# A change to a kernel

A Trainium2 kernel in raw Bass. Each change is traced through the code before it is run; then its result is given, and at the end why.

## The inputs

From the reference program:

~~~python
kernel_name = 'mk_macaron_d1_jaxref_r4_38c966'
~~~

The reference program's inputs, by name, type and shape:

~~~text
L0_attn_x: float32 [4, 512, 512]
L0_attn_w_in: float32 [2560, 512]
L0_attn_w_out: float32 [512, 512]
L0_ffn_switch_w: float32 [8, 262144]
L0_ffn_switch_b: float32 [8]
L0_ffn_w1: float32 [8, 32, 32]
L0_ffn_b1: float32 [8, 32]
L0_ffn_w2: float32 [8, 32, 32]
L0_ffn_b2: float32 [8, 32]
L0_ffn_w3: float32 [512, 512]
L0_ffn_b3: float32 [512]
~~~

## The kernel

This version passes the check below. Parts that the changes do not touch are left out, as marked.

~~~python
from contextlib import ExitStack
import concourse.bass as bass
from concourse import mybir
P = 128
ALU = mybir.AluOpType
ACT = mybir.ActivationFunctionType
AX = mybir.AxisListType
F32 = mybir.dt.float32
F32R = mybir.dt.float32r
BF16 = mybir.dt.bfloat16
B, S, D = 4, 512, 512
NT = S // P
KC = D // P
E, TOPK = 8, 2
HD = 32
HPC = P // HD
CHUNK = 64
ROLES = 5
GUARD = 1e-6
LN_EPS = 1e-5
RMS_EPS = 1.1920928955078125e-07
A_MIN, A_MAX = 0.6, 0.9995
TAKEN = -3e38
FB = HD + 1
RT = 2
RC = HD // RT
PAIR = 2
HALF = PAIR * HD
JOB_Q, JOB_A, JOB_V, JOB_K, JOB_G = range(ROLES)
IN_JOBS = ROLES * KC
H_JOBS = TOPK * KC
class Steps:
    def __init__(self, eng, sem):
        self.eng, self.sem, self.base, self.n = eng, sem, 0, 0
    def mark(self, ins):
        self.n += 1
        ins.then_inc(self.sem, 1)
        return self.base + self.n
    def wait(self, value):
        self.eng.wait_ge(self.sem, value)
    def do(self, ins):
        self.wait(self.mark(ins))
def macaron_kernel(nc, x, w_in, w_out, switch_w, switch_b, w1, b1, w2, b2, w3, b3, out):
    x2_dram = nc.dram_tensor("x2_dram", (B, S, D), F32).ap()
    with ExitStack() as ctx:
        def sb(name, shape, dt=F32, into=ctx):
            return into.enter_context(nc.sbuf_tensor(name, shape, dt))
        def sem(name):
            return ctx.enter_context(nc.semaphore(name))
# ... lines 50 to 157 left out
        def weights(of):
            return dict(sel=of[0:2], w1_hi=of[2], w1_lo=of[3], w2_hi=of[4], w2_lo=of[5])
# ... lines 160 to 167 left out
        def is_late(f):
            return isinstance(f, int) and f >= B
        def ffn_set(f):
            return (late1 if f % 2 else late0) if is_late(f) else ffn0
        def ffn_input(f):
            if isinstance(f, int) and f > B:
                return ((xa1, s_xa1, 16), (x1p, s_xa2, 16), (xa, s_xa, 16 * (B + 1)))[f - B - 1]
            if isinstance(f, int) and f == 0:
                return xa, s_x0, NT - 1
            return xa, s_xa, 16 * f
        def hid_set(f, c):
            return hid1 if is_late(f) and c % 2 else hid0
        banks = [ctx.enter_context(nc.psum_tensor(f"bank{i}", [P, 512], F32)) for i in range(8)]
# ... lines 181 to 187 left out
        SW_PARTS = [1, 1, 4, 4]
# ... lines 189 to 228 left out
        s_t2h = sem("s_t2h")
        s_t2a = sem("s_t2a")
        s_t2v = sem("s_t2v")
# ... lines 232 to 247 left out
        FIRST = ["O0", "O1", "O2", "O3", "W0", "W1", "W2", "W3"]
        ROW = ["A0", "A1", "O0", "O1", "O2", "O3", "A2", "W0", "W1", "W2", "W3", "A3"]
        row_base = len(FIRST)
        last_base = row_base + (B - 1) * len(ROW)
        late_base = last_base + NT
        def bank_of(job, name=None):
            return {"A2": t_bank[0], "last A2": t_bank[0], "last A3": t_bank[1]}.get(name, o_bank[job % 2])
        def job_first(name):
            return FIRST.index(name)
        def job_row(b, name):
            return b * len(ROW) + (row_base + ROW.index(name))
        def job_last(name):
            return last_base + int(name[1])
        def b2_of(f):
            if isinstance(f, int):
                return b2_col[:, f % B:f % B + 1]
            return b2_row[:]
        def job_ffn(f, name):
            if is_late(f):
                return job_late(f, name)
            return job_first(name) if isinstance(f, int) and f == 0 else job_row(f - 1, name)
        def job_late(f, name):
            n, r = int(name[1]), f - B
            if name[0] == "O":
                return late_base + (n if r == 0 else KC + 8 * (r - 1) + 2 * n + 1)
            return late_base + KC + (8 * r + 2 * n if r < B - 1 else 8 * (B - 1) + n)
        EVENTS = [(0, t, 0, B) for t in range(NT)]
        EVENTS += [(1, 0, 0, B - 1), (1, 1, 0, B - 1), (1, 0, B - 1, B), (1, 1, B - 1, B),
                   (1, 2, 0, B - 1), (1, 2, B - 1, B), (1, 3, 0, B - 1), (1, 3, B - 1, B)]
        def event(phase, t, whole):
            return 1 + max(n for n, (p, u, lo, hi) in enumerate(EVENTS) if (p, u) == (phase, t)
                           and (whole or lo == 0))
        def mm3(pe, res, a_hi, a_lo, b_hi, b_lo, start, stop):
            pe.matmul(res, a_hi, b_hi, start=start, stop=False)
            pe.matmul(res, a_hi, b_lo, start=False, stop=False)
            return pe.matmul(res, a_lo, b_hi, start=False, stop=stop)
# ... lines 284 to 286 left out
            def row_of(src, f):
                return src[f].rearrange("(t p) d -> p t d", p=P)
            def chunk_load(src, t, rows):
                dst = xa if t % 2 == 0 else x1p
                sp.dma_start(dst[:, 0:rows], src[0:rows, t * P:(t + 1) * P, :].rearrange("b p d -> p b d")
                             ).then_inc(s_xr[t % 2], 16)
            def first_load(t):
                sp.dma_start(first_chunk[t][:], x[:, t * P:(t + 1) * P, :].rearrange("b p d -> p b d")
                             ).then_inc(s_xc[t], 16)
            def weight_load(t):
                n = E * D // SW_PARTS[t]
                src = switch_w[:, t].rearrange("p d e c -> p (d e c)")
                dst = route_w[:, t].rearrange("p d e c -> p (d e c)")
                for i in range(SW_PARTS[t]):
                    sp.dma_start(dst[:, i * n:(i + 1) * n], src[:, i * n:(i + 1) * n]).then_inc(s_sw[t][i], 16)
# ... lines 302 to 319 left out
            def store_x2(b, t, src, job):
                sp.wait_ge(s_obf, job + 1)
                sp.dma_start(x2_dram[b, t * P:(t + 1) * P, :], src[:, t, :]).then_inc(s_x2, 16)
# ... lines 323 to 357 left out
        def _(pe):
            def route(phase):
                if phase == 1:
                    pe.wait_ge(s_obf, last_base + 1)
                for t in range(NT):
                    if phase == 0 and t == NT - 1:
                        for c in range(KC):
                            t1(0, c, None, False)
                    pe.wait_ge(s_rn, event(phase, t, True))
                    xn = xnw if t % 2 == 0 else xnr
                    for d in range(D // HD):
                        if d % (D // HD // SW_PARTS[t]) == 0:
                            pe.wait_ge(s_sw[t][d // (D // HD // SW_PARTS[t])], 16 * (phase + 1))
                        for j in range(RT):
                            tile = slice(j * B * RC, (j + 1) * B * RC)
                            mm = pe.matmul(o_bank[0][tile, 0:E * RC], xn[:, d * P:(d + 1) * P][:, tile],
                                           route_w[:, t, d, :, j * RC:(j + 1) * RC],
                                           start=(t == 0 and d == 0), stop=(t == NT - 1 and d == D // HD - 1))
                    mm.then_inc(s_rm, 1)
            def logits(phase):
                if phase == 1:
                    pe.wait_ge(s_obf, last_base + 2)
                pe.wait_ge(s_mix, phase + 1)
                pe.matmul(o_bank[1][:, 0:B * E], ones[:], lmix[:].rearrange("p b e -> p (b e)"),
                          start=True, stop=True).then_inc(s_lg, 1)
            def t1(f, c, after_row, after_ffn):
                if c == 0:
                    pe.wait_ge(s_xn, NT * (f + 1))
                if c >= 2:
                    pe.wait_ge(s_xtl, KC * f + c - 1)
                elif after_row is not None:
                    pe.wait_ge(s_mse if c == 0 else s_qn, KC * (after_row + 1))
                elif after_ffn:
                    pe.wait_ge(s_xtl, KC * f - 1 + c)
                for t in range(NT):
                    src = x1[:, t, c * P:(c + 1) * P] if isinstance(f, int) and f == 0 else (
                        xnw[:, t * D + c * P:t * D + (c + 1) * P])
                    tp = pe.transpose(t_bank[c % 2][:, t * P:(t + 1) * P], src, ident[:])
                tp.then_inc(s_t1, 1)
            def hidden(f, c, after_row, after_ffn):
                use = ffn_set(f)
                if c == 0:
                    pe.wait_ge(s_sel[0], f + 1)
                pe.wait_ge(s_t1e, KC * f + c + 1)
                pe.wait_ge(s_xtl, KC * f + c + 1)
                for k in range(PAIR):
                    j = PAIR * c + k
                    if j >= 4:
                        pe.wait_ge(s_gelu, H_JOBS * f + j - 3)
                    elif after_row is not None:
                        pe.wait_ge(s_ina, IN_JOBS * after_row + 17 + j)
                    elif after_ffn:
                        pe.wait_ge(s_gelu, H_JOBS * f - 3 + j)
                half = [slice(k * HALF, (k + 1) * HALF) for k in range(PAIR)]
                dst = [in_bank[(PAIR * c + k) % 4][:] for k in range(PAIR)]
                for k in range(PAIR):
                    pe.matmul(dst[k], use["w1_hi"][half[k], :], use["xt_hi"][half[k], c, :], start=True, stop=False)
                for k in range(PAIR):
                    pe.matmul(dst[k], use["w1_lo"][half[k], :], use["xt_hi"][half[k], c, :], start=False, stop=False)
                for k in range(PAIR):
                    pe.matmul(dst[k], use["w1_hi"][half[k], :], use["xt_lo"][half[k], c, :], start=False,
                              stop=True).then_inc(s_h, 1)
            def bank_free(job):
                pe.wait_ge(s_obf, job - 1)
            def experts_out(f, c, job, bank, first=False):
# ... lines 423 to 433 left out
                    mm = mm3(pe, bank[:], use["w2_hi"][:].rearrange("p j c -> p (j c)")[:, out_cols],
                             use["w2_lo"][:].rearrange("p j c -> p (j c)")[:, out_cols], hi[:, k, :],
                             lo[:, k, :], False, k == PAIR - 1)
                mm.then_inc(s_ob, 1)
            def project(t, bank, a_hi, a_lo, w_hi, w_lo, chunks=range(KC), chunk_wait=lambda k: None):
                tok = slice(t * P, (t + 1) * P)
                for k in chunks:
                    chunk_wait(k)
                    mm = mm3(pe, bank[:], a_hi[:, k, tok], a_lo[:, k, tok], w_hi[:, k, :], w_lo[:, k, :],
                             k == 0, k == KC - 1)
                if chunks[-1] == KC - 1:
                    mm.then_inc(s_ob, 1)
            def w3_tile(f, t, job, bank):
                use = ffn_set(f)
                def z_ready(k):
                    if t == 0:
                        pe.wait_ge(s_obf, job_ffn(f, f"O{k}") + 1)
                bank_free(job)
                project(t, bank, use["z_hi"], use["z_lo"], w3_hi, w3_lo, chunk_wait=z_ready)
            def out_tile(b, t, bank, chunks=range(KC)):
                if t == 0:
                    pe.wait_ge(s_yh, KC * b + chunks[-1] + 1)
                    pe.wait_ge(s_yl, KC * b + chunks[-1] + 1)
                project(t, bank, y_hi, y_lo, wo_hi, wo_lo, chunks)
            def t2(b, t):
                if t == 0:
                    pe.wait_ge(s_gelu, H_JOBS * (b + 1))
                pe.wait_ge(s_xn1, NT * b + t + 1)
                for c in range(KC):
                    tp = pe.transpose(in_bank[t][:, c * P:(c + 1) * P],
                                      xnw[:, t * D + c * P:t * D + (c + 1) * P], ident[:])
                tp.then_inc(s_t2, 1)
            def q_sums(b, c):
                pe.wait_ge(s_sq, KC * b + c + 1)
                if c >= 1:
                    pe.wait_ge(s_mse, KC * b + c)
                for t in range(NT):
                    mm = pe.matmul(t_bank[0][:, t * HPC:(t + 1) * HPC], q_sq[:, t * P:(t + 1) * P],
                                   head_of[:], start=True, stop=True)
                mm.then_inc(s_ms, 1)
            def q_scales(b, c):
                pe.wait_ge(s_rsw, KC * b + c + 1)
                if c >= 1:
                    pe.wait_ge(s_qn, KC * b + c)
                for t in range(NT):
                    mm = pe.transpose(t_bank[1][:, t * P:(t + 1) * P],
                                      rs_wide[:, t].rearrange("p j c -> p (j c)"), ident[:])
                mm.then_inc(s_rst, 1)
            def in_part(b, first):
                for c in range(KC):
                    if first:
                        pe.wait_ge(s_whi, c + 1)
                        pe.wait_ge(s_wlo, (1, 2, 4, 3)[c])
                    for r in range(ROLES):
                        j = ROLES * c + r
                        bank = in_bank[j % 4]
                        if j >= 4:
                            pe.wait_ge(s_ina, IN_JOBS * b + j - 3)
                        if j == 0:
                            pe.wait_ge(s_t2h, NT * (b + 1))
                            for k in range(KC):
                                pe.matmul(bank[:], win_hi[:, c, r, k, :], xh[:, k, :], start=(k == 0), stop=False)
                            pe.wait_ge(s_t2v, NT * (b + 1))
                            for k in range(KC):
                                pe.matmul(bank[:], win_hi[:, c, r, k, :], xl[:, k, :], start=False, stop=False)
                            pe.wait_ge(s_t2a, NT * (b + 1))
                        else:
                            for k in range(KC):
                                pe.matmul(bank[:], win_hi[:, c, r, k, :], xh[:, k, :], start=(k == 0), stop=False)
                                pe.matmul(bank[:], win_hi[:, c, r, k, :], xl[:, k, :], start=False, stop=False)
                                if k == 1 and r == JOB_A:
                                    q_sums(b, c)
                                if k == 1 and r == JOB_K:
                                    q_scales(b, c)
                        for k in range(KC):
                            mm = pe.matmul(bank[:], win_lo[:, c, r, k, :], xbf[:, k, :], start=False,
                                           stop=(k == KC - 1))
                        mm.then_inc(s_in, 1)
            def row_end(b):
                f = b + 1
                def do(name, chunks=range(KC)):
                    job, n = job_row(b, name), int(name[1])
                    bank = bank_of(row_base + ROW.index(name), name)
                    if name[0] == "O":
                        experts_out(f, n, job, bank)
                    elif name[0] == "W":
                        w3_tile(f, n, job, bank)
                    else:
                        if chunks[0] == 0 and bank in o_bank:
                            bank_free(job)
                        if isinstance(b, int) and b == 0 and name == "A0":
                            pe.wait_ge(s_woh, 1)
                            pe.wait_ge(s_wol, 1)
                        out_tile(b, n, bank, chunks)
                for c in range(KC):
                    t1(f, c, b, False)
                    if c < 2:
                        do(f"A{c}", range(KC - 1))
                hidden(f, 0, b, False)
                hidden(f, 1, b, False)
                for name in ("A0", "A1"):
                    do(name, range(KC - 1, KC))
                do("O0")
                hidden(f, 2, b, False)
                do("O1")
                hidden(f, 3, b, False)
                do("O2")
                do("A2", range(2))
                do("O3")
                do("A2", range(2, KC))
                for t in range(NT - 1):
                    do(f"W{t}")
                t2(f, 0)
                do("W3")
                t2(f, 1)
                do("A3", range(2))
                t2(f, 2)
                do("A3", range(2, KC))
                t2(f, 3)
            pe.wait_ge(s_pc, 1)
            route(0)
            logits(0)
            hidden(0, 0, None, False)
            hidden(0, 1, None, False)
            for c in range(KC):
                job = job_first(f"O{c}")
                experts_out(0, c, job, bank_of(job), c < 2)
                if c < 2:
                    hidden(0, c + 2, None, False)
            pe.wait_ge(s_w3h, 1)
            pe.wait_ge(s_w3l, 1)
            for t in range(NT):
                if t == 3:
                    t2(0, 0)
                job = job_first(f"W{t}")
                w3_tile(0, t, job, bank_of(job))
            for t in range(1, NT):
                t2(0, t)
            in_part(0, True)
            row_end(0)
            with pe.Fori(1, B - 1) as b:
                in_part(b, False)
                row_end(b)
            in_part(B - 1, False)
            for chunks in (range(KC - 1), range(KC - 1, KC)):
                for t in range(NT):
                    if chunks[0] == 0:
                        if t < 2:
                            bank_free(job_last(f"A{t}"))
                        else:
                            pe.wait_ge(s_mse if t == 2 else s_qn, KC * B)
                    out_tile(B - 1, t, bank_of(job_last(f"A{t}"), f"last A{t}"), chunks)
            route(1)
            pe.wait_ge(s_obf, late_base)
            for c in range(KC):
                t1(B, c, B - 1, False)
                if c == 1:
                    logits(1)
            hidden(B, 0, B - 1, False)
            hidden(B, 1, B - 1, False)
            for f in range(B, 2 * B):
                for c in range(KC):
                    if f > B:
                        job = job_late(f - 1, f"W{c}")
                        w3_tile(f - 1, c, job, bank_of(job))
                    job = job_late(f, f"O{c}")
                    experts_out(f, c, job, bank_of(job))
                    if c < 2:
                        hidden(f, c + 2, B - 1, f > B)
                    if f + 1 < 2 * B:
                        if c in (1, 2):
                            t1(f + 1, 2 * c - 2, None, True)
                            t1(f + 1, 2 * c - 1, None, True)
                        if c == 3:
                            hidden(f + 1, 0, None, True)
                            hidden(f + 1, 1, None, True)
            for t in range(NT):
                job = job_late(2 * B - 1, f"W{t}")
                w3_tile(2 * B - 1, t, job, bank_of(job))
        @block.scalar
        def _(act):
            def table_loads():
                for n, w in enumerate((w1, w2)):
                    act.dma_start(tab[n][:, 0:HD, :], w.partition_broadcast(HPC)).then_inc(s_small, 16)
                act.dma_start(tab[1][:, HD, :], b1.partition_broadcast(HPC)).then_inc(s_small, 16)
                act.dma_start(b2_tab[:], b2.partition_broadcast(HPC)).then_inc(s_small, 16)
                act.dma_start(b3_half[:], b3.partition_broadcast(P)).then_inc(s_small, 16)
                act.dma_start(sw_bias[:], switch_b.partition_broadcast(P)).then_inc(s_small, 16)
            def load_table(func):
                act.activation(table_out[:], two[:], func)
            def route_exp(phase):
                act.wait_ge(s_sh, phase + 1)
                act.activation(probs[:], lg[:], ACT.Exp).then_inc(s_exp, 1)
            def t1_out(f, c):
                use = ffn_set(f)
                act.wait_ge(s_t1, KC * f + c + 1)
                act.activation(use["xt_hi"][:, c, :], t_bank[c % 2][:], ACT.Copy).then_inc(s_t1e, 1)
            def gelu(f, c):
                if c == 0:
                    act.wait_ge(s_sel[1], f + 1)
                for k in range(TOPK):
                    act.wait_ge(s_h, H_JOBS * f + TOPK * c + k + 1)
                    if is_late(f) or not (isinstance(f, int) and f == 0 and c == 0):
                        bufs = 2 if is_late(f) else 1
                        act.wait_ge(s_hl, H_JOBS * f + TOPK * (c - bufs) + k + 1)
                    act.activation(hid_set(f, c)[0][:, k, :], in_bank[(TOPK * c + k) % 4][:], ACT.Gelu,
                                   bias=ffn_set(f)["sel"][1][:, HD:FB]).then_inc(s_gelu, 1)
            def hidden_hi(f, c, read_job):
                src, hi, _ = hid_set(f, c)
                if read_job is not None:
                    act.wait_ge(s_ob, read_job + 1)
                for k in range(TOPK):
                    act.wait_ge(s_gelu, H_JOBS * f + TOPK * c + k + 1)
                    act.activation(hi[:, k, :], src[:, k, :], ACT.Copy).then_inc(s_hh, 1)
            def z_out(f, c, job):
                act.wait_ge(s_ob, job_ffn(f, f"O{c}") + 1)
                use = ffn_set(f)
                act.activation(use["z_hi"][:, c, :], bank_of(job)[:], ACT.Identity,
                               bias=b2_of(f)).then_inc(s_zh, 1)
            def ffn(f, job, begun):
                t1_out(f, 0)
                t1_out(f, 1)
                begun()
                gelu(f, 0)
                t1_out(f, 2)
                gelu(f, 1)
                t1_out(f, 3)
                for c in range(KC):
                    z_out(f, c, job(f"O{c}"))
                    if c < 2:
                        gelu(f, c + 2)
            def t2_out(b):
                for t in range(NT):
                    act.wait_ge(s_t2, NT * b + t + 1)
                    src = in_bank[t][:].rearrange("p (c s) -> p c s", c=KC)
                    cols = slice(t * P, (t + 1) * P)
                    act.activation(xh[:, :, cols], src, ACT.Copy).then_inc(s_t2h, 1)
                    act.activation(xbf[:, :, cols], src, ACT.Copy).then_inc(s_t2a, 1)
            def y_out(b, c):
                act.wait_ge(s_y, KC * b + c + 1)
                act.activation(y_hi[:, c, :], yt[:], ACT.Copy).then_inc(s_yh, 1)
            def group(b, c):
                def bank(r):
                    act.wait_ge(s_in, IN_JOBS * b + ROLES * c + r + 1)
                    return in_bank[(ROLES * c + r) % 4][:]
                src = bank(JOB_Q)
                if c >= 1:
                    act.wait_ge(s_ms, KC * b + c)
                act.activation(q_sq[:], src, ACT.Square).then_inc(s_sq, 1)
                if c >= 1:
                    act.wait_ge(s_qm, KC * b + c)
                act.activation(qt[:], src, ACT.Copy).then_inc(s_ina, 1)
                act.wait_ge(s_ms, KC * b + c + 1)
                if c >= 1:
                    act.wait_ge(s_rs, KC * b + c)
                act.activation(ms[:], t_bank[0][:, 0:NT * HPC], ACT.Identity, scale=1.0 / HD,
                               bias=rms_eps[:]).then_inc(s_mse, 1)
                src = bank(JOB_A)
                act.activation(decay[:], src, ACT.Sigmoid, bias=two[:]).then_inc(s_ina, 1)
                src = bank(JOB_V)
                if c >= 1:
                    act.wait_ge(s_y, KC * b + c)
                    y_out(b, c - 1)
                act.activation(vt[:], src, ACT.Copy).then_inc(s_ina, 1)
                src = bank(JOB_K)
                act.activation(kt[:], src, ACT.Tanh).then_inc(s_ina, 1)
                src = bank(JOB_G)
                act.activation(gt[:], src, ACT.Sigmoid).then_inc(s_ina, 1)
            def attention(b):
                for c in range(KC):
                    group(b, c)
            def row_ffn(b):
                def begun():
                    y_out(b, KC - 1)
                    load_table(ACT.Gelu)
                ffn(b + 1, lambda name: row_base + ROW.index(name), begun)
                t2_out(b + 1)
                load_table(ACT.Sigmoid)
            def split_in(g):
                act.wait_ge(s_raw[2 + g], 16)
                act.activation(win_hi[:, g].rearrange("p r k n -> p (r k n)"), raw[:, (g + 2) % 3, :],
                               ACT.Copy).then_inc(s_whi, 1)
            def first_ffn():
                for c in range(KC):
                    t1_out(0, c)
                act.wait_ge(s_raw[0], 16)
                act.activation(w3_hi[:], w3_raw[:], ACT.Copy, scale=0.5).then_inc(s_w3h, 1)
                route_exp(0)
                gelu(0, 0)
                gelu(0, 1)
                split_in(0)
                for c in range(KC):
                    z_out(0, c, job_first(f"O{c}"))
                    if c < 2:
                        gelu(0, c + 2)
            table_loads()
            for t in range(1, NT):
                act.wait_ge(s_xc[t], 16)
                if t == 1:
                    act.wait_ge(s_rn, event(0, 0, True))
                act.activation(xa[:, t, :], first_chunk[t][:, 0, :], ACT.Copy).then_inc(s_x0, 1)
            act.wait_ge(s_small, 16 * 6)
            act.activation(b3_half[:], b3_half[:], ACT.Copy, scale=0.5).then_inc(s_b3, 1)
            act.wait_ge(s_pc, 1)
            first_ffn()
            for g in range(1, KC):
                split_in(g)
            t2_out(0)
            load_table(ACT.Sigmoid)
            act.wait_ge(s_raw[1], 16)
            act.activation(wo_hi[:], wo_raw[:], ACT.Copy).then_inc(s_woh, 1)
            act.wait_ge(s_wlo, 3)
            attention(0)
            row_ffn(0)
            with act.Fori(1, B - 1) as b:
                attention(b)
                row_ffn(b)
            attention(B - 1)
            y_out(B - 1, KC - 1)
            for c in range(KC):
                t1_out(B, c)
            route_exp(1)
            for c in range(2):
                gelu(B, c)
                hidden_hi(B, c, None)
            for f in range(B, 2 * B):
                for c in range(KC):
                    z_out(f, c, job_late(f, f"O{c}"))
                    if f + 1 < 2 * B:
                        if c in (1, 2):
                            t1_out(f + 1, 2 * c - 2)
                            t1_out(f + 1, 2 * c - 1)
                        if c == 3:
                            for n in range(2):
# ... lines 768 to 800 left out
            def route_rstd(n):
                _, t, lo, hi = EVENTS[n]
                pool.wait_ge(s_rv, n + 1)
                pool.tensor_tensor(rstd[:, lo:hi, t], mv[:, lo:hi, t, 1], neg_half[:, 0:hi - lo],
                                   ALU.pow).then_inc(s_rp, 1)
            def residual_bias(f, t):
                ap = ffn_input(f)[0][:, t, :]
                pool.wait_ge(s_xn, NT * f + t + 1)
                pool.tensor_tensor(ap, ap, b3_half[:], ALU.add).then_inc(s_xb, 1)
            def ln_rstd(b):
                for t in range(NT):
                    pool.wait_ge(s_v1, NT * b + t + 1)
                    pool.tensor_tensor(rstd1[:, t:t + 1], mv1[:, t, 1:2], neg_half[:, 0:1],
                                       ALU.pow).then_inc(s_p1, 1)
            def group(b, c):
                pool.wait_ge(s_mse, KC * b + c + 1)
                if c >= 1:
                    pool.wait_ge(s_rsw, KC * b + c)
                pool.tensor_tensor(rs[:], ms[:], neg_half[:], ALU.pow).then_inc(s_rs, 1)
                pool.wait_ge(s_rs, KC * b + c + 1)
                if c >= 1:
                    pool.wait_ge(s_rst, KC * b + c)
                pool.tensor_tensor(rs_wide[:].rearrange("p t j c -> p (t j) c"),
                                   rs[:].unsqueeze(2).to_broadcast([P, NT * HPC, HD]),
                                   ones[:, 0:1].unsqueeze(2).to_broadcast([P, NT * HPC, HD]),
                                   ALU.mult).then_inc(s_rsw, 1)
# ... lines 827 to 859 left out
        def _(ve):
            own = Steps(ve, s_ve)
            def route_event(n):
# ... lines 863 to 870 left out
                def src(b):
                    return x1[:, t, :] if lo > 0 else slot[:, b, :]
# ... lines 873 to 877 left out
                own.wait(m)
                ve.tensor_scalar(mv[:, lo:hi, t, 1], mv[:, lo:hi, t, 1], LN_EPS, None, ALU.add).then_inc(s_rv, 1)
                ve.wait_ge(s_rp, n + 1)
                if phase == 0:
# ... lines 882 to 891 left out
                def over_e(ap):
                    return ap.unsqueeze(2).to_broadcast([P, B, E])
# ... lines 894 to 919 left out
            def by_half(phase):
                own.do(ve.tensor_copy(pick_p[0:HALF], pick[0:HALF, :, 0, :]))
                own.do(ve.tensor_copy(pick_p[HALF:P], pick[HALF:P, :, 1, :]))
            def gate(phase):
                ve.wait_ge(s_exp, phase + 1)
                own.do(ve.tensor_reduce(red[:], probs[:], AX.X, ALU.add))
                own.do(ve.reciprocal(red[:], red[:]))
                own.do(ve.tensor_tensor(probs[:], probs[:], red[:].unsqueeze(2).to_broadcast([P, B, E]), ALU.mult))
                m = own.mark(ve.tensor_tensor(pick_g[:], pick_p[:], probs[:], ALU.mult))
                n = own.mark(ve.tensor_tensor(eq[:], pick[:, :, 0, :], pick[:, :, 1, :], ALU.add))
                own.wait(m)
                m = own.mark(ve.tensor_reduce(gate_p[:], pick_g[:], AX.X, ALU.add))
                own.wait(n)
                own.do(ve.tensor_tensor(eq[:], eq[:], probs[:], ALU.mult))
                own.do(ve.tensor_tensor(eq[:], eq[:], b2_tab[:].unsqueeze(1).to_broadcast([P, B, E]), ALU.mult))
                own.do(ve.tensor_reduce(b2_col[:], eq[:], AX.X, ALU.add))
                own.wait(m)
            def select(row, f, n):
                use = ffn_set(f)
                w_diag = use["w_diag"]
                if n == 0:
                    prod, out = use["prod"][:, :, 0:HD, :], use["sel"][0]
                    for k in range(TOPK):
                        m = own.mark(ve.tensor_tensor(
                            prod[:, k], tab[0][:, 0:HD, :],
                            pick[:, bass.ds(row, 1), k, :].to_broadcast([P, HD, E]), ALU.mult))
                    own.wait(m)
                    for k in range(TOPK):
                        m = own.mark(ve.tensor_reduce(out[:, k, :], prod[:, k], AX.X, ALU.add))
                    own.wait(m)
                    for k in range(TOPK):
                        m = own.mark(ve.tensor_tensor(
                            w_diag[:, k], out[:, k, :].unsqueeze(1).to_broadcast([P, PAIR, HD]),
                            pair_of[:].unsqueeze(2).to_broadcast([P, PAIR, HD]), ALU.mult))
                    own.wait(m)
                    full = w_diag[:].rearrange("p k j c -> p (k j c)")
                    hi, lo = use["w1_hi"][:], use["w1_lo"][:]
                else:
                    prod, out = use["prod"][:, 0], use["sel"][1]
                    own.do(ve.tensor_tensor(prod, tab[1][:], pick_p[:, bass.ds(row, 1), :].to_broadcast([P, FB, E]),
                                            ALU.mult))
                    own.do(ve.tensor_reduce(out[:], prod, AX.X, ALU.add))
                    own.do(ve.scalar_tensor_tensor(
                        out=w_diag[:, 0], in0=out[:, 0:HD].unsqueeze(1).to_broadcast([P, PAIR, HD]),
                        scalar=gate_p[:, bass.ds(row, 1)], in1=pair_of[:].unsqueeze(2).to_broadcast([P, PAIR, HD]),
                        op0=ALU.mult, op1=ALU.mult))
                    if is_late(f):
                        ve.wait_ge(s_pad, 2)
                    full = w_diag[:, 0].rearrange("p j c -> p (j c)")
                    hi, lo = use["w2_hi"][:, 1, :], use["w2_lo"][:, 1, :]
                    if not isinstance(f, int):
                        own.mark(ve.tensor_copy(b2_row[:], b2_col[:, bass.ds(row, 1)]))
                own.do(ve.tensor_copy(hi, full))
                ve.tensor_tensor(lo, full, hi, ALU.subtract).then_inc(s_sel[n], 1)
                ve.wait_ge(s_sel[n], f + 1)
            def normalise(f, row):
                src, *loaded = ffn_input(f)
                ve.wait_ge(*loaded)
                for t in range(NT):
                    ve.tensor_scalar(xnw[:, t * D:(t + 1) * D], src[:, t, :], mv[:, bass.ds(row, 1), t, 0],
                                     rstd[:, bass.ds(row, 1), t], ALU.subtract, ALU.mult).then_inc(s_xn, 1)
            def split_hidden(f, c, read_job):
                src, hi, lo = hid_set(f, c)
                for k in range(TOPK):
                    ve.wait_ge(s_gelu, H_JOBS * f + TOPK * c + k + 1)
                    if k == 0 and read_job is not None:
                        ve.wait_ge(s_ob, read_job + 1)
                    own.do(ve.tensor_copy(hi[:, k, :], src[:, k, :]))
                    ve.tensor_tensor(lo[:, k, :], src[:, k, :], hi[:, k, :], ALU.subtract).then_inc(s_hl, 1)
            def hidden_lo(f, c):
                src, hi, lo = hid_set(f, c)
                for k in range(TOPK):
                    ve.wait_ge(s_hh, H_JOBS * (f - B) + TOPK * c + k + 1)
                    ve.tensor_tensor(lo[:, k, :], src[:, k, :], hi[:, k, :], ALU.subtract).then_inc(s_hl, 1)
            def xt_split(f, c):
                ve.wait_ge(s_t1e, KC * f + c + 1)
                use = ffn_set(f)
                ve.tensor_tensor(use["xt_lo"][:, c, :], t_bank[c % 2][:], use["xt_hi"][:, c, :],
                                 ALU.subtract).then_inc(s_xtl, 1)
            def z_split(f, c, bank):
                use = ffn_set(f)
                ve.wait_ge(s_zh, KC * f + c + 1)
                ve.scalar_tensor_tensor(out=use["z_lo"][:, c, :], in0=bank[:], scalar=b2_of(f),
                                        in1=use["z_hi"][:, c, :], op0=ALU.add, op1=ALU.subtract).then_inc(s_obf, 1)
            def w3_add(f, t, job, bank):
                ve.wait_ge(s_xb, NT * f + t + 1)
                ve.wait_ge(s_ob, job + 1)
                ve.tensor_tensor(x1[:, t, :], bank[:], ffn_input(f)[0][:, t, :],
                                 ALU.add).then_inc(s_obf, 1)
            def norm1(f, t):
                ve.wait_ge(s_p1, NT * f + t + 1)
                ve.tensor_scalar(xnw[:, t * D:(t + 1) * D], x1[:, t, :], mv1[:, t, 0:1], rstd1[:, t:t + 1],
                                 ALU.subtract, ALU.mult).then_inc(s_xn1, 1)
            def w3_norm(f, t, job, bank):
                w3_add(f, t, job, bank)
                ve.wait_ge(s_obf, job + 1)
                m = own.mark(ve.bn_stats(stats[:, t, :], x1[:, t, :]))
                own.wait(m)
                if t >= 1:
                    norm1(f, t - 1)
                else:
                    ve.tensor_copy(fence[:], neg_half[:, 0:1])
                own.do(ve.bn_aggr(mv1[:, t, :], stats[:, t, :]))
                ve.tensor_scalar(mv1[:, t, 1:2], mv1[:, t, 1:2], LN_EPS, None, ALU.add).then_inc(s_v1, 1)
                if t == NT - 1:
                    t2_lo(f, 0)
                    norm1(f, t)
                    for u in range(1, NT):
                        t2_lo(f, u)
            def out_add(t, job, bank, src, dst):
                ve.wait_ge(s_ob, job + 1)
                ve.tensor_tensor(dst[:, t, :], src[:, t, :], bank[:], ALU.add).then_inc(s_obf, 1)
            def t2_lo(b, t):
                ve.wait_ge(s_t2a, NT * b + t + 1)
                cols = slice(t * P, (t + 1) * P)
                ve.tensor_tensor(xl[:, :, cols], in_bank[t][:].rearrange("p (c s) -> p c s", c=KC),
                                 xh[:, :, cols], ALU.subtract).then_inc(s_t2v, 1)
            def group(b, c):
                job = IN_JOBS * b + ROLES * c
                ve.wait_ge(s_ina, job + JOB_A + 1)
                own.do(ve.tensor_scalar(decay[:], decay[:], A_MIN, A_MAX, ALU.max, ALU.min))
                first = decay[:].rearrange("p (n s) -> p n s", s=CHUNK)[:, :, 0:1]
                own.do(ve.tensor_scalar(starts[:].rearrange("p (n s) -> p n s", s=CHUNK)[:, :, 0:1], first,
                                        1.0 / GUARD, None, ALU.mult))
                pref_done = own.mark(ve.tensor_tensor_scan(pref[:], decay[:], starts[:], 0.0, ALU.mult, ALU.max))
                ve.wait_ge(s_rst, KC * b + c + 1)
                ve.tensor_tensor(qt[:], qt[:], t_bank[1][:], ALU.mult).then_inc(s_qn, 1)
                ve.wait_ge(s_ina, job + JOB_K + 1)
                own.do(ve.tensor_tensor(kt[:], kt[:], vt[:], ALU.mult))
                own.wait(pref_done)
                own.do(ve.scalar_tensor_tensor(out=pref[:], in0=pref[:], scalar=1.0, in1=kt[:],
                                               op0=ALU.min, op1=ALU.mult))
                own.do(ve.tensor_tensor_scan(kt[:], decay[:], pref[:], 0.0, ALU.mult, ALU.add))
                ve.wait_ge(s_qn, KC * b + c + 1)
                ve.tensor_tensor(yt[:], qt[:], kt[:], ALU.mult).then_inc(s_qm, 1)
                ve.wait_ge(s_qm, KC * b + c + 1)
                own.do(ve.tensor_tensor(yt[:], yt[:], vt[:], ALU.subtract))
                ve.wait_ge(s_ina, job + JOB_G + 1)
                own.do(ve.tensor_tensor(yt[:], yt[:], gt[:], ALU.mult))
                ve.tensor_tensor(yt[:], yt[:], vt[:], ALU.add).then_inc(s_y, 1)
            def y_low(b, c):
                ve.wait_ge(s_yh, KC * b + c + 1)
                ve.tensor_tensor(y_lo[:, c, :], yt[:], y_hi[:, c, :], ALU.subtract).then_inc(s_yl, 1)
            def split_in(g):
                ve.wait_ge(s_whi, g + 1)
                ve.tensor_tensor(win_lo[:, g].rearrange("p r k n -> p (r k n)"), raw[:, (g + 2) % 3, :],
                                 win_hi[:, g].rearrange("p r k n -> p (r k n)"), ALU.subtract).then_inc(s_wlo, 1)
            def attention(b, before):
                for c in range(KC):
                    group(b, c)
                    before(c)
                    y_low(b, c)
            ve.wait_ge(s_pc, 1)
            for n in range(NT):
                route_event(n)
            for c in range(KC):
                xt_split(0, c)
            ve.wait_ge(s_small, 16 * 6)
            choose(0)
            select(0, 0, 0)
            by_half(0)
            gate(0)
            select(0, 0, 1)
            ve.wait_ge(s_w3h, 1)
            ve.scalar_tensor_tensor(out=w3_lo[:], in0=w3_raw[:], scalar=0.5, in1=w3_hi[:], op0=ALU.mult,
                                    op1=ALU.subtract).then_inc(s_w3l, 1)
            split_hidden(0, 0, None)
            for c in range(KC):
                job = job_first(f"O{c}")
                if c < KC - 1:
                    split_hidden(0, c + 1, job)
                z_split(0, c, bank_of(job))
            split_in(0)
            for t in range(NT):
                job = job_first(f"W{t}")
                w3_norm(0, t, job, bank_of(job))
            split_in(1)
            split_in(3)
            own.do(ve.memset(starts[:], 0.0))
            def row(b, weights=False):
                def before(c):
                    if weights and c == 0:
                        split_in(2)
                    if weights and c == 1:
                        ve.wait_ge(s_woh, 1)
                        ve.tensor_tensor(wo_lo[:], wo_raw[:], wo_hi[:], ALU.subtract).then_inc(s_wol, 1)
                    if c == 0:
                        select(b + 1, b + 1, 0)
                        select(b + 1, b + 1, 1)
                    if c == 1:
                        normalise(b + 1, b + 1)
                    if c == KC - 1:
                        xt_split(b + 1, 0)
                        xt_split(b + 1, 1)
                attention(b, before)
                split_hidden(b + 1, 0, None)
                xt_split(b + 1, 2)
                for name in ROW:
                    job, n = job_row(b, name), int(name[1])
                    bank = bank_of(row_base + ROW.index(name), name)
                    if name[0] == "O":
                        if n < KC - 1:
                            split_hidden(b + 1, n + 1, job)
                        if n == 0:
                            xt_split(b + 1, 3)
                        z_split(b + 1, n, bank)
                        if n == 1:
                            own.do(ve.tensor_copy(x1p[:, NT - 1, :], x1[:, NT - 1, :]))
                    elif name[0] == "W":
                        w3_norm(b + 1, n, job, bank)
                    elif n < NT - 1:
                        out_add(n, job, bank, x1, x1p)
                    else:
                        out_add(n, job, bank, x1p, x1p)
            row(0, True)
            base = own.base + own.n
            with ve.Fori(1, B - 1) as b:
                own.base, own.n = base + (b - 1) * VE_ROW_STEPS, 0
                row(b)
                assert own.n == VE_ROW_STEPS, own.n
            own.base, own.n = base + (B - 2) * VE_ROW_STEPS, 0
            def early(c):
                if c in (1, 2):
                    route_event(NT + c - 1)
            attention(B - 1, early)
            for t in range(NT):
                out_add(t, job_last(f"A{t}"), bank_of(job_last(f"A{t}"), f"last A{t}"), x1, x1)
                if t < 2:
                    ve.wait_ge(s_obf, job_last(f"A{t}") + 1)
                    route_event(NT + 2 + t)
            ve.wait_ge(s_obf, late_base)
            for n in range(NT + 4, len(EVENTS)):
                route_event(n)
            ve.wait_ge(s_rm, 2 * NT - 1)
            normalise(B, 0)
            choose(1)
            for c in range(KC):
                xt_split(B, c)
            select(0, B, 0)
            by_half(1)
            gate(1)
            select(0, B, 1)
            hidden_lo(B, 0)
            hidden_lo(B, 1)
            normalise(B + 1, 1)
            for f in range(B, 2 * B):
                for c in range(KC):
                    if f > B:
                        job = job_late(f - 1, f"W{c}")
                        if f > B + 1:
                            ve.wait_ge(s_out[c], 16 * (f - B - 1))
                        elif c == 0:
                            ve.wait_ge(s_x2, 16 * NT * B)
                        w3_add(f - 1, c, job, bank_of(job))
                    if f + 1 < 2 * B:
                        if c == 0 and f > B:
                            ve.wait_ge(s_t1, KC * (f + 1))
                            normalise(f + 1, f + 1 - B)
                        if c in (1, 2):
                            select(f + 1 - B, f + 1, c - 1)
                    z_split(f, c, bank_of(job_late(f, f"O{c}")))
                    if f + 1 < 2 * B:
                        if c in (1, 2):
                            xt_split(f + 1, 2 * c - 2)
                            xt_split(f + 1, 2 * c - 1)
                        if c == 3:
                            hidden_lo(f + 1, 0)
                            hidden_lo(f + 1, 1)
                    if c < 2:
                        hidden_lo(f, c + 2)
            for t in range(NT):
                job = job_late(2 * B - 1, f"W{t}")
                ve.wait_ge(s_out[t], 16 * (B - 1))
                w3_add(2 * B - 1, t, job, bank_of(job))
VE_ROW_STEPS = 61
def kernel(**inputs):
    import numpy as np
    import concourse.bacc as bacc
    from concourse.bass_utils import run_bass_kernel_spmd
    a = {k.replace("L0_attn_", "").replace("L0_ffn_", ""): np.asarray(v) for k, v in inputs.items()}
    w_in = a["w_in"].reshape(5, KC, P, KC, P)[[0, 3, 2, 1, 4]].transpose(1, 4, 0, 3, 2)
    arrays = {
        "x": a["x"],
        "w_in": w_in.reshape(KC, P, ROLES * KC * P),
        "w_out": a["w_out"].T.reshape(KC, P, D).transpose(1, 0, 2),
        "switch_w": a["switch_w"].reshape(E, NT, P, D // HD, HD).transpose(2, 1, 3, 0, 4),
        "switch_b": a["switch_b"],
        "w1": a["w1"].transpose(2, 1, 0),
        "b1": a["b1"].T,
        "w2": a["w2"].transpose(2, 1, 0),
        "b2": a["b2"].T,
        "w3": a["w3"].T.reshape(KC, P, D).transpose(1, 0, 2),
        "b3": a["b3"],
    }
    nc = bacc.Bacc("TRN2", target_bir_lowering=False, num_devices=1)
    feed, args = {}, []
    for name, arr in arrays.items():
        arr = np.ascontiguousarray(arr)
        feed[f"in_{name}"] = arr
        args.append(nc.dram_tensor(f"in_{name}", arr.shape, mybir.dt.from_np(arr.dtype), kind="ExternalInput").ap())
    args.append(nc.dram_tensor("out_0", (B, S, D), F32, kind="ExternalOutput").ap())
    macaron_kernel(nc, *args)
    r = run_bass_kernel_spmd(nc, [feed], core_ids=[0])
    return r.results[0]["out_0"]
~~~

## The check

Each version is built for the chip and then run in the instruction-level simulator with its race detector on. The run must end, and the outputs must be finite and agree with the reference within bounds. A version can fail by a data race, a semaphore race, a deadlock, NaN or inf, wrong values, a read of memory that it has not written, or a refusal by the build. The simulator fills memory that was never written with NaN and refuses most reads of bytes that still belong to an earlier tile.

## Change 1, to the kernel above

~~~diff
--- before.py
+++ after.py
@@ -525,14 +525,15 @@
                             pe.wait_ge(s_woh, 1)
                             pe.wait_ge(s_wol, 1)
                         out_tile(b, n, bank, chunks)
-                for c in range(KC):
+                for c in range(2):
                     t1(f, c, b, False)
-                    if c < 2:
-                        do(f"A{c}", range(KC - 1))
+                    do(f"A{c}", range(KC - 1))
+                t1(f, 2, b, False)
                 hidden(f, 0, b, False)
-                hidden(f, 1, b, False)
                 for name in ("A0", "A1"):
                     do(name, range(KC - 1, KC))
+                t1(f, 3, b, False)
+                hidden(f, 1, b, False)
                 do("O0")
                 hidden(f, 2, b, False)
                 do("O1")
@@ -546,9 +547,9 @@
                 t2(f, 0)
                 do("W3")
                 t2(f, 1)
-                do("A3", range(2))
+                do("A3", range(KC - 1))
                 t2(f, 2)
-                do("A3", range(2, KC))
+                do("A3", range(KC - 1, KC))
                 t2(f, 3)
             pe.wait_ge(s_pc, 1)
             route(0)
@@ -654,10 +655,10 @@
                 t1_out(f, 0)
                 t1_out(f, 1)
                 begun()
+                t1_out(f, 2)
                 gelu(f, 0)
-                t1_out(f, 2)
+                t1_out(f, 3)
                 gelu(f, 1)
-                t1_out(f, 3)
                 for c in range(KC):
                     z_out(f, c, job(f"O{c}"))
                     if c < 2:
@@ -1015,16 +1016,16 @@
                 ve.wait_ge(s_obf, job + 1)
                 m = own.mark(ve.bn_stats(stats[:, t, :], x1[:, t, :]))
                 own.wait(m)
-                if t >= 1:
+                if 1 <= t < NT - 1:
                     norm1(f, t - 1)
                 else:
                     ve.tensor_copy(fence[:], neg_half[:, 0:1])
                 own.do(ve.bn_aggr(mv1[:, t, :], stats[:, t, :]))
                 ve.tensor_scalar(mv1[:, t, 1:2], mv1[:, t, 1:2], LN_EPS, None, ALU.add).then_inc(s_v1, 1)
                 if t == NT - 1:
-                    t2_lo(f, 0)
+                    norm1(f, t - 1)
                     norm1(f, t)
-                    for u in range(1, NT):
+                    for u in range(NT):
                         t2_lo(f, u)
             def out_add(t, job, bank, src, dst):
                 ve.wait_ge(s_ob, job + 1)
@@ -1110,10 +1111,8 @@
                         normalise(b + 1, b + 1)
                     if c == KC - 1:
                         xt_split(b + 1, 0)
-                        xt_split(b + 1, 1)
                 attention(b, before)
-                split_hidden(b + 1, 0, None)
-                xt_split(b + 1, 2)
+                xt_split(b + 1, 1)
                 for name in ROW:
                     job, n = job_row(b, name), int(name[1])
                     bank = bank_of(row_base + ROW.index(name), name)
@@ -1129,6 +1128,10 @@
                         w3_norm(b + 1, n, job, bank)
                     elif n < NT - 1:
                         out_add(n, job, bank, x1, x1p)
+                        if n == 0:
+                            split_hidden(b + 1, 0, None)
+                        if n == 1:
+                            xt_split(b + 1, 2)
                     else:
                         out_add(n, job, bank, x1p, x1p)
             row(0, True)
~~~

### Trace

1. The hunks, in order.
 - `row_end` start (PE): t1(f,2) still precedes hidden(f,0). t1(f,3) and hidden(f,1) follow the last chunks of A0 and A1. Touches t_bank, in_bank[0..3], o_bank, s_t1, s_h, s_ob.
 - `row_end` end (PE): A3 is cut 3+1 chunks instead of 2+2, around t2(f,2).
 - `ffn` (ACT): order becomes t1_out 2, gelu 0, t1_out 3, gelu 1. Touches s_t1e, s_gelu.
 - `w3_norm` (VE): at t=3 the filler is the fence copy. Then come norm1(2), norm1(3), t2_lo(0..3). Before, t2_lo(f,0) preceded norm1(3). Touches xnw, xl, in_bank, s_xn1, s_t2v.
 - `row` (VE): xt_split(1) moves after `attention`. split_hidden(0) moves after A0's add and xt_split(2) after A1's add. Touches t_bank, s_xtl, s_hl.

2. Can the new start of `row_end` deadlock? Take b=0, f=1.
 - PE t1(1,0), A0 chunks 0..2 (s_yh and s_yl at 3), t1(1,1), A1 chunks 0..2. t1(1,2) waits `s_xtl >= KC * f + c - 1` = 5, which is xt_split(1,0) in `before(3)`. That itself waits for s_t1e 5 and queues on VE behind group(0,3).
 - hidden(1,0) needs s_t1e 5, s_xtl 5 and s_ina 17 and 18, which are the attention jobs.
 - A0 chunk 3 needs s_yh 4 and s_yl 4. `begun` runs y_out(0,3) after t1_out(1,1), whose transpose is already issued. VE runs y_low(0,3) straight after xt_split(1,0).
 - t1(1,3) needs s_xtl 6, from xt_split(1,1), which itself waits for s_t1e 6 and queues on VE behind y_low(0,3).
 - ACT t1_out(1,3) stands behind gelu(1,0). That needs hidden(1,0), issued before t1(1,3). No cycle.

3. Does gelu(1,1) get its buffer back? It waits `s_hl` at 8*1 + 2*(1-1) + k + 1 = 9 and 10, from split_hidden(1,0). VE reaches that after out_add A0, which waits for A0's s_ob. PE signals it at chunk 3, before hidden(1,1). split_hidden(1,0) needs s_gelu 9 and 10 from gelu(1,0), earlier on ACT. The chain ends. out_add A1 and xt_split(1,2) need A1 chunk 3 and t1_out(1,2), both earlier on their queues.

4. Do the transpose banks hold? t1(1,2) overwrites t_bank[0] after s_xtl 5. That VE read follows s_t1e 5, so ACT's read is also done. t1(1,3) overwrites t_bank[1] after s_xtl 6 in the same way. A2 writes t_bank[0] after hidden(1,2), which waited for s_xtl 7, so xt_split(1,2) has read it. Clean.

5. Do the counted semaphores still mean the same jobs? s_xtl runs 0,1,2,3; s_t1e 0..3; s_hl 0..3; s_h pairs 0..3. s_ob runs A0, A1, O0, O1, O2, O3, A2, W0..W3, A3, matching ROW. On VE, `own` marks are moved, none added or removed, so 61 stands. The internals of experts_out are left out; its inputs h_hi and h_lo of chunk 0 are still written before O0's add on VE, and O0 does not precede what VE needs for them.

6. A3 with `range(KC - 1)`: its job index is 19, so o_bank[1]. bank_free waits for s_obf up to W2, the previous user. Chunk 0 starts, chunk 3 stops and increments s_ob. The y chunks were already awaited at A0. Correct.

7. Can t2 stall with the moved norm1? t2(f,2) needs s_xn1 for t=2, which norm1(f,2) gives after W3's add; W3 is issued before t2(f,1). norm1(f,3) needs s_p1 from pool, fed by s_v1 just before. It no longer waits behind t2_lo(f,0). No deadlock. The fence copy takes norm1's place between `own.wait(m)` and bn_aggr; `fence` and `neg_half` are already used this way at t=0.

8. What did the position of t2_lo(f,0) order? It reads in_bank[0] on VE: `ve.tensor_tensor(xl[:, :, cols], in_bank[t][:]...`. The next writer of in_bank[0] is in_part, j=0: `pe.wait_ge(s_t2h, NT * (b + 1))`, then four matmuls into `in_bank[0]`, the first with start. Only afterwards comes `pe.wait_ge(s_t2v, NT * (b + 1))`.
 So at the first write the s_t2v wait has not been passed. With b=0 the wait is s_t2h >= 4.

9. Does s_t2h imply the VE read? Its fourth increment is ACT's xh copy for t=3, after s_t2 >= 4, after t2(0,3), which waits s_xn1 >= 4, set by norm1(0,3).
 - Old order: t2_lo(0,0) was issued before norm1(0,3). The Trainium skill says VectorE's queue is strict FIFO and has a drain between operations, so the read preceded the increment.
 - New order: norm1(0,3) increments s_xn1 first, then t2_lo(0,0) is issued. Its read lies after the increment, and the chain says nothing about it.
 ACT's own reads of in_bank[0], xh and xbf for t=0, come before xh for t=3 on the FIFO queue, so those remain covered. The VE read alone is loose.

10. Does another wait close it? Before j=0 PE does A3 chunk 3 (none in row 0's entry) and t2(f,3), with only s_xn1. In the first in_part there are s_whi >= 1 and s_wlo >= 1; s_wlo 1 comes from split_in(0), before w3_norm. `if j >= 4` excludes s_ina. ACT's t2_out waits only s_t2. Pool's part here feeds s_p1, earlier than norm1(3). For the Fori trips and b=B-1, in_part(b, False) has even fewer waits. So in_bank[0] is read by t2_lo(f,0) and written by PE j=0 with nothing between, in every row.
 Banks 1..3 are safe: j=1 is issued after the s_t2v wait. xl is read only after s_t2v.

11. How close in time? After norm1(3), VE runs t2_lo(0), a 512-element PSUM read, while PE does four transposes and ACT one copy. The read may well finish first, so values would perhaps be right. But no semaphore orders them, and the Trainium skill says a TensorE write and a VectorE read of one bank and quadrant at once is a PSUM collision. A race detector judges by ordering, not by luck.

12. Weighing: the PE, ACT and VE reorderings of the row start close on s_xtl, s_hl and s_yl, with no cycle. The unordered pair on in_bank[0] exists on every schedule, first at in_part(0). The forecast is a data race on PSUM between t2_lo(f,0) and in_part's first matmuls.

Verdict before the run: it fails with a data race (chance of passing: 5 in 100).

### Result

The version failed with a data race.

~~~text
PsumBankConflict: PSUM bank conflict (core 0): PE WRITE(bank0) and the earlier DVE READ(bank0) both use PSUM bank 0, partitions 0-31, and nothing orders them: the earlier instruction is DVE instruction #144 and engine PE is only synchronized with DVE instructions through #143.
Prior Instruction I-4157 : DVE TensorTensor wait:S[s_t2a]>=1 out=[dt.float32r@xl_set:[[2048, 128], [512, 4], [1, 128]]] in=[dt.float32@bank0_set:[[512, 128], [1, 512]], dt.float32r@xh_set:[[2048, 128], [512, 4], [1, 128]]] op=AluOpType.subtract  update:S[s_t2v]++1
Current Instruction I-527 :  PE Matmult wait:S[s_t2h]>=4 out=[dt.float32@bank0_set:[[512, 128], [1, 512]]] in=[dt.float32r@xh_set:[[2048, 128], [1, 512]], dt.float32r@win_hi_set:[[10240, 128], [1, 128]]] start_tensor_calc=True stop_tensor_calc=False tile_size=(128, 128) tile_position=(0, 0) 
~~~

## Trying a fix

Steps 8 to 10 found it. The DVE TensorTensor waiting on `s_t2a` >= 1 is `t2_lo(0, 0)`, instruction #144; the PE Matmult waiting on `s_t2h` >= 4 is the opening matmul of `in_part(0, True)` into `bank0`. PE knows DVE only through #143. PE must wait for that read before its first write.

~~~diff
--- before.py
+++ after.py
@@ -492,4 +492,5 @@
                         if j == 0:
                             pe.wait_ge(s_t2h, NT * (b + 1))
+                            pe.wait_ge(s_t2v, NT * b + 1)
                             for k in range(KC):
                                 pe.matmul(bank[:], win_hi[:, c, r, k, :], xh[:, k, :], start=(k == 0), stop=False)
~~~

In every row, `s_t2v` reaches `NT * b + 1` when `t2_lo(b, 0)` completes, so its read of `in_bank[0]` now precedes the first write. The read needs only `s_t2a`, fed by transposes that PE issued earlier, so no cycle arises. Later increments follow in order on the VE queue, and the full count is still awaited before `xl` is read. `norm1(f, t)` keeps its early place. The remaining risk is a second fault in the reordered row start or in left-out code. Chance of passing: 86 in 100.

The patched version passed the check.

The pass confirms in the simulator that one more wait on `s_t2v` orders the read before the first write; the patched version was not run on a chip. The patch cures the fault. Placing `t2_lo(f, 0)` between the two `norm1` calls would also order the read, ahead of the last `s_xn1` increment; that was not run. "The read needs only `s_t2a`" is false: it also queues behind `norm1(f, t)`, which waits for `s_p1`.

## Why change 1 failed

The deciding rule, from the Trainium skill's PSUM page, is that a PE write and a VectorE read of one bank and quadrant must be ordered. Before the change, `t2_lo(f, 0)` was issued ahead of `norm1(f, t)` at t=3, so the wait on `s_t2h` covered the read.

On a chip the pair is equally unordered, and the PSUM page says an overlap raises PSUM_COLLISION and returns wrong data. Whether the two would overlap in time is not run.

The trace in hindsight. Steps 8 and 9 decided it, and step 10 ruled out every other wait. Step 5 set experts_out aside as left out, and the verdict did not rest on it. The patched version keeps every hunk of the change, the reordered row start, the 3+1 split of A3 and the early `norm1(f, t)` included, so its pass bears out the conclusions of steps 2 to 7 in the simulator. Step 2's list of what `hidden(1, 0)` needs is incomplete: it also waits for `s_sel[0]` >= 2, which `select(1, 1, 0)` gives in `before(0)`. Step 11's guess that the read may finish first remains not run.

To carry over. When a PSUM read is moved later on VectorE, find the next PE writer of that bank and follow the waits ahead of its first write back to VectorE increments. Among those increments, one from the read itself or from a compute instruction or a drain behind it on the VectorE queue covers the read; a wait a few matmuls later does not protect the first write.
